# A change to a kernel

A Trainium2 kernel in raw Bass. Each change is traced through the code before it is run; then its result is given, and at the end why.

## The inputs

The reference program's inputs, by name, type and shape:

~~~text
L0_attn_a_x: float32 [16, 256, 128]
L0_attn_a_w_in: float32 [384, 128]
L0_attn_a_b_in: float32 [384]
L0_attn_a_w_out: float32 [128, 128]
L0_attn_a_b_out: float32 [128]
L0_attn_b_W_x: float32 [128, 96]
L0_attn_b_W_dt: float32 [64, 128]
L0_attn_b_b_dt: float32 [128]
L0_attn_b_A_log: float32 [128, 16]
L0_attn_b_D: float32 [128]
L0_attn_b_W_out: float32 [128, 128]
L0_attn_b_b_out: float32 [128]
L0_ffn_gate_w: float32 [128, 8]
L0_ffn_w1: float32 [8, 128, 512]
L0_ffn_w2: float32 [8, 512, 128]
~~~

## The kernel

This version passes the check below. Parts that the changes do not touch are left out, as marked.

~~~python
from contextlib import ExitStack
import concourse.bass as bass
from concourse import mybir
P = 128
F32 = mybir.dt.float32
F32R = mybir.dt.float32r
U32 = mybir.dt.uint32
I32 = mybir.dt.int32
ALU = mybir.AluOpType
ACT = mybir.ActivationFunctionType
AX = mybir.AxisListType
LN_EPS = 1e-5
SCAN_EPS = 1e-12
class Progress:
    def __init__(self, sem, events):
        self.sem, self.events, self.told = sem, events, 0
    def at(self, event, b):
        return self.sem, b * len(self.events) + (self.events.index(event) + 1)
    def done(self, event):
        assert self.events[self.told % len(self.events)] == event, (event, self.events[self.told % len(self.events)])
        self.told += 1
        return self.sem, 1
class Runs:
    def __init__(self, sem, events):
        self.sem, self.events, self.told = sem, events, 0
        self.flat = [(r, e) for r, names in enumerate(events) for e in names]
    def at(self, event, r):
        return self.sem, self.flat.index((r, event)) + 1
    def done(self, event, r):
        assert self.flat[self.told] == (r, event), (self.flat[self.told], r, event)
        self.told += 1
        return self.sem, 1
class Parts:
    def __init__(self, *parts):
        self.parts = parts
    def of(self, event):
        return next(p for p in self.parts if event in p.events)
    def at(self, event, b):
        return self.of(event).at(event, b)
    def done(self, event):
        return self.of(event).done(event)
def moe_hybrid_kernel(nc, x, wqkT, wvT, b_qk, b_v, woT, b_o, W_x, W_dt, b_dt, A_logT, D_skip, W_out, b_out2,
                      gate_w, w1, w2, out):
    NSEQ, L, D = x.shape
    T = L // P
    H = 16
    DH = D // H
    E, _, FF = w1.shape
    FC = FF // P
    R = W_dt.shape[0]
    N = A_logT.shape[0] // D
    SCALE = float(DH) ** -0.5
    assert D == P and T == 2 and FC == 4 and E == 8 and N == 16
    HALVES = 16
    ROUNDS = H
    K = 2
    GROUPS = {1: (4, 4, 4, 4), 2: (6, 4, 3, 2, 1)}
    group_of = {ly: [(g, q) for g, n in enumerate(sizes) for q in range(n)] for ly, sizes in GROUPS.items()}
    GT = {ly: T * max(sizes) for ly, sizes in GROUPS.items()}
    GTM = max(GT.values())
    def slots_of(ly, g):
        return GROUPS[ly][g] * T * K
    def blocks_of(ly, g):
        return (slots_of(ly, g) * P - E) // P + E
    def late(b):
        return b >= LATE
    def last_of_group(ly, b):
        g, q = group_of[ly][b]
        return q == GROUPS[ly][g] - 1
    RUNS = [(1, 0), (1, 1), (1, 2), (1, 3), (2, 0), (2, 1), (2, 2), (2, 3), (2, 4)]
    NBS = [blocks_of(*run) for run in RUNS]
    FIRST = [sum(NBS[:r]) for r in range(len(RUNS))]
    NSLOTS = [slots_of(*run) for run in RUNS]
    NB = max(NBS)
    STORES = [-(-n // 4) for n in NBS]
    SEGS = sorted(set(NSLOTS))
    RING = 6
    ZEROS = 2 * -(-NB // (4 * RING))
    CHUNK = [sum(STORES[:r]) for r in range(len(RUNS))]
# ... lines 80 to 86 stand in the diff
    CHUNKS = T * N * D // 512
    x_v = x.rearrange("b (c p) d -> b p c d", p=P)
    out_v = out.rearrange("b (c p) d -> b p c d", p=P)
    ctx = ExitStack()
    with ctx:
        def sb(name, shape, dt=F32):
            return ctx.enter_context(nc.sbuf_tensor(name, shape, dt))
        def bank(name):
            return ctx.enter_context(nc.psum_tensor(name, [P, 512], F32))
        def sem(name):
            return ctx.enter_context(nc.semaphore(name))
        ident = sb("ident", [P, P])
        upto = sb("upto", [P, P])
        seg = {n: sb(f"seg{n}", [P, E, n]) for n in SEGS}
        thr = sb("thr", [P, E])
        iotab = sb("iotab", [P, NB])
        after = sb("after", [P, P])
        ones = sb("ones", [P, P])
        iota8 = sb("iota8", [P, E])
        tick = sb("tick", [P, 3])
        copy_rows = sb("copy_rows", [P, 4])
        ln_eps = sb("ln_eps", [P, 1])
        scan_eps = sb("scan_eps", [P, 1])
        wqk_s = sb("wqk_s", [P, HG, 2, P])
        wv_s = sb("wv_s", [P, P])
        bqk_s = sb("bqk_s", [P, HG, 2])
        bqk_m = sb("bqk_m", [P, HG, 2])
        bv_s = sb("bv_s", [P, P])
        wo_s = sb("wo_s", [P, P])
        bo_s = sb("bo_s", [P, P])
        wx_s = sb("wx_s", [P, R + 2 * N])
        wdt_s = sb("wdt_s", [R, P])
        bdt_s = sb("bdt_s", [P, P])
        Abc = sb("Abc", [P, N * D])
        D_s = sb("D_s", [P, P])
        wout_s = sb("wout_s", [P, P])
        bout_s = sb("bout_s", [P, P])
        gate_s = sb("gate_s", [P, E])
        X = sb("X", [P, NSEQ, T, P])
        a_st = sb("a_st", [P, T, 6])
        a_mv = sb("a_mv", [P, T, 2])
        a_lv = sb("a_lv", [P, T])
        a_rs = sb("a_rs", [P, T])
        a_xn = sb("a_xn", [P, T, P])
        a_xnT = sb("a_xnT", [P, L])
        qk = sb("qk", [P, HG, 2, L], F32R)
        v_b = sb("v_b", [P, 2, T, P])
        oTs = sb("oTs", [P, L])
        nmx_b = sb("nmx_b", [P, 2, T, H])
        Z_b = sb("Z_b", [P, 2, T, H])
        rz = sb("rz", [P, T, H])
        attsum = sb("attsum", [P, T, H])
        s_st = sb("s_st", [P, T, 6])
        s_mv = sb("s_mv", [P, T, 2])
        s_lv = sb("s_lv", [P, T])
        s_rs = sb("s_rs", [P, T])
        u_s = sb("u_s", [P, T, P])
        uT = sb("uT", [P, L])
        yTs = sb("yTs", [P, L])
        dlrT = sb("dlrT", [R, L])
        bc_b = sb("bc_b", [P, 2, T, 2 * N])
        dneg = sb("dneg", [P, T, P])
        delta = sb("delta", [P, T, P])
        du_b = sb("du_b", [P, 2, T, P])
        Rs_b = sb("Rs_b", [P, 2, T, P])
        SLOTS, REC_SLOTS = 4, 8
        rings = sb("rings", [P, SLOTS + REC_SLOTS, 4 * D])
        Pw = sb("Pw", [P, T, N * D])
        ysum = sb("ysum", [P, 4 * D])
        y_b = sb("y_b", [P, 2, T, P])
        uD_b = sb("uD_b", [P, 2, T, P])
        p_st = sb("p_st", [P, T, 6])
        p_mv = sb("p_mv", [P, T, 2])
        p_lv = sb("p_lv", [P, T])
        p_rs = sb("p_rs", [P, T])
        xnT = {1: sb("p_xnT", [P, L]), 2: sb("q_xnT", [P, L])}
        q_st = sb("q_st", [P, T, 6])
        q_mv = sb("q_mv", [P, T, 2])
        q_lv = sb("q_lv", [P, T])
        q_rs = sb("q_rs", [P, T])
        xnb, top, topi, eb, gbuf, pos, tw = ({} for _ in range(7))
        for ly in (1, 2):
            xnb[ly] = sb(f"xnb{ly}", [P, 2, GT[ly], P])
            top[ly] = sb(f"top{ly}", [P, GT[ly], 8])
            topi[ly] = sb(f"topi{ly}", [P, GT[ly], 8], U32)
            eb[ly] = sb(f"eb{ly}", [P, len(GROUPS[ly]), NB], I32)
            gbuf[ly] = sb(f"gbuf{ly}", [P, 2, T, K, P])
            pos[ly] = sb(f"pos{ly}", [P, len(GROUPS[ly]), GT[ly] * K], U32)
            tw[ly] = sb(f"tw{ly}", [P, len(GROUPS[ly]), GT[ly], K])
# ... lines 176 to 179 left out
        hot_b = sb("hot", [P, E * GTM * K])
# ... lines 181 to 218 left out
        def round_of(half, later=0):
# ... lines 220 to 265 left out
        ROUTE = ["diff", "hot", "sum", "rec", "w", "inc", "gt", "nb", "iend", "ist", "a1", "a2", "a3", "a4", "posf", "pos", "le", "cnt", "eb"]
        prep_dve, prep_act, prep_pe, route_dve, route_act, route_pe, comb_dve = ({} for _ in range(7))
        for ly in (1, 2):
            prep_dve[ly] = Parts(Progress(sem(f"prep{ly}_dve"), ["st0", "stats0", "stats1", "xn0", "xn"]),
                                 Progress(sem(f"prep{ly}_top_dve"), ["top0", "top1", "topi"]))
            prep_act[ly] = Parts(Progress(sem(f"prep{ly}_act"), ["ln", "rstd"]), Progress(sem(f"prep{ly}_xnT_act"), ["xnT"]))
            prep_pe[ly] = Progress(sem(f"prep{ly}_pe"), ["xnT", "lg"])
            route_dve[ly] = Progress(sem(f"route{ly}_dve"), ROUTE)
# ... lines 274 to 287 left out
        def rows_scattered(r):
            return s_scat[r % 2], 16 * sum(NSLOTS[r % 2:r + 1:2])
# ... lines 290 to 294 left out
        def stores_done(r, j):
            return 16 * (sum(len(range(j % 2, s, 2)) for s in STORES[:r]) + j // 2 + 1)
        def all_stored(r, parity):
            return 16 * sum(len(range(parity, s, 2)) for s in STORES[:r + 1])
# ... lines 299 to 307 left out
        def final_at(n, half, later=0):
            return [b for p, h, bs in FINAL for b in bs if (n - p) * HALVES + half - h == later]
        def prepared(n):
            early = tail_s.get(n - 1)
            return [(b, 0) for b in [early] if b is not None and not late(b)] + [(b, 3) for b in [tail_s.get(n)] if b is not None and late(b)]
        def routed(n):
            return [(ly, group_of[ly][b][0]) for ly, b in [(1, tail_a.get(n))] + [(2, b) for b, _ in prepared(n)]
                    if b is not None and last_of_group(ly, b)]
        def last_prepared(n):
            return (prepared(n) or [(None, 0)])[-1][0]
# ... lines 318 to 359 left out
        def _(sp):
# ... lines 361 to 403 left out
            def begin(r):
                ly, g = RUNS[r]
                sp.wait_ge(*route_dve[ly].at("eb", g))
# ... lines 407 to 434 left out
        def _(pool):
# ... lines 436 to 502 left out
            def scan_rest(b):
                pool.wait_ge(*scan_dve.at("u", b))
                if late(b - 2):
                    pool.wait_ge(*late_pe.at("Y7", b - 2 - LATE))
# ... lines 507 to 516 left out
            def scatter_rows(ly, g, n):
                r = RUNS.index((ly, g))
                if n == 0:
                    pool.wait_ge(*route_dve[ly].at("pos", g))
# ... lines 521 to 527 left out
            def gather_rows(ly, b, m):
                g, q = group_of[ly][b]
# ... lines 530 to 538 left out
            def phase(n):
# ... lines 540 to 544 left out
                for half in range(HALVES):
# ... lines 546 to 555 left out
                    if half == 0 and ct is not None and not late(ct):
                        scan_sum(ct, 5)
                    if half == 2 and ct is not None and not late(ct):
                        scan_sum(ct, 6)
                    if half == 4 and ct is not None and not late(ct):
                        scan_sum(ct, 7)
                        scan_skip(ct)
                    if half in (0, 2, 4) and ct is not None and late(ct):
                        late_fold(ct, 5 + half // 2)
                    if half % 2 == 0 and half >= 6 and cm is not None and late(cm):
# ... lines 566 to 568 left out
                    if half in (8, 10, 12) and cm is not None and not late(cm):
# ... lines 570 to 582 left out
        def _(act):
# ... lines 584 to 634 left out
            def scan_L(b, k):
                act.wait_ge(*scan_act.at(f"E{k}", b))
                if late(b - 1):
                    act.wait_ge(*late_pe.at(f"Y{k}", b - 1 - LATE))
# ... lines 639 to 647 left out
            def late_yT(b):
                act.wait_ge(*late_pe.at("Y7", b - LATE))
# ... lines 650 to 653 left out
            def route_exp(ly, g):
                act.wait_ge(*route_dve[ly].at("diff", g))
                n = GROUPS[ly][g] * T
# ... lines 657 to 667 left out
            def phase(n):
                a, at, c, cm, ct = (m.get(n) for m in (head, tail_a, front, middle, tail_s))
                for half in range(HALVES):
# ... lines 671 to 687 left out
                    if half == 6 and ct is not None and late(ct):
                        late_yT(ct)
                    if half == 9 and ct is not None and late(ct):
                        rstd(prep_act[2], prep_dve[2], ct, q_mv, q_lv, q_rs)
                    if at is not None and half == (10 if relaxed(at) else 8):
                        rstd(prep_act[1], prep_dve[1], at, p_mv, p_lv, p_rs)
# ... lines 694 to 701 left out
                    if half == 12 and ct is not None and not late(ct):
                        scan_yT(ct)
                    if half == 14 and ct is not None and not late(ct):
                        rstd(prep_act[2], prep_dve[2], ct, q_mv, q_lv, q_rs)
# ... lines 706 to 728 left out
        def _(dve):
# ... lines 730 to 762 left out
                                                    op1=ALU.subtract)
                last.then_inc(*attn_dve.done(f"qk{g}"))
            def attn_v(b):
                dve.wait_ge(*attn_pe.at("v", b))
                dve.tensor_tensor(v_b[:, b % 2], mp[:, 0:T * P].rearrange("p (c d) -> p c d", c=T),
                                  bv_s[:].unsqueeze(1).broadcast_to([P, T, P]), ALU.add).then_inc(*attn_dve.done("v"))
            def attn_max(b, r):
                dve.wait_ge(*attn_pe.at(f"score{r}", b))
                dve.tensor_reduce(nmx_b[:, b % 2, :, r], sc[round_bank(b, r)][:].rearrange("p (c m) -> p c m", c=T), AX.X, ALU.max,
                                  negate=True).then_inc(*attn_dve.done(f"max{r}"))
            def attn_out(b):
                dve.wait_ge(*attn_act.at(f"exp{ROUNDS - 1}", b))
                dve.reciprocal(rz[:], Z_b[:, b % 2]).then_inc(*attn_dve.done("rz"))
                dve.wait_ge(*attn_dve.at("rz", b))
                dve.tensor_tensor(attsum[:], Z_b[:, b % 2], rz[:], ALU.mult).then_inc(*attn_dve.done("attsum"))
                dve.wait_ge(*attn_dve.at("attsum", b))
                v = v_b[:, b % 2].rearrange("p c (h d) -> p (c h) d", d=DH)
                dve.tensor_tensor(v, v,
                                  attsum[:].rearrange("p c h -> p (c h)").unsqueeze(2).broadcast_to([P, T * H, DH]),
                                  ALU.mult).then_inc(*attn_dve.done("o"))
            def attn_add(b):
                dve.wait_ge(*attn_pe.at("out", b))
                dve.wait_ge(*attn_pool.at("xb", b))
                dve.tensor_tensor(X[:, b], mp[:, 0:T * P].rearrange("p (c d) -> p c d", c=T), X[:, b],
                                  ALU.add).then_inc(*attn_dve.done("x1"))
            def scan_stats(b):
                dve.wait_ge(*comb_dve[1].at("x", b))
                stats(scan_dve, b, s_st, s_mv)
            def scan_norm(b):
                normalise(scan_dve, scan_act, b, s_mv, s_rs, u_s, ("u0", "u"))
            def scan_dpre(b):
                dve.wait_ge(*scan_pe.at("dpre", b))
                dve.tensor_tensor(delta[:], ma[:, 0:T * P].rearrange("p (c d) -> p c d", c=T),
                                  bdt_s[:].unsqueeze(1).broadcast_to([P, T, P]), ALU.add).then_inc(*scan_dve.done("dpre"))
                dve.wait_ge(*scan_dve.at("dpre", b))
                dve.scalar_tensor_tensor(out=dneg[:], in0=delta[:], scalar=-1.0, in1=delta[:], op0=ALU.mult,
                                         op1=ALU.min).then_inc(*scan_dve.done("dneg"))
            def scan_delta(b):
                dve.wait_ge(*scan_act.at("log", b))
                dve.scalar_tensor_tensor(out=delta[:], in0=delta[:], scalar=0.0, in1=dneg[:], op0=ALU.max,
                                         op1=ALU.add).then_inc(*scan_dve.done("delta"))
                dve.wait_ge(*scan_dve.at("delta", b))
                wait_latest(dve, (scan_dve, f"P{CHUNKS - 1}", b - 2))
                dve.tensor_tensor(du_b[:, b % 2], delta[:], u_s[:], ALU.mult).then_inc(*scan_dve.done("du"))
            def scan_inputs(b, k):
                c, _, states = quarter(k)
                bc, du = bc_b[:, b % 2], du_b[:, b % 2]
                dve.wait_ge(*scan_act.at(f"L{k}", b))
                if k == 0:
                    dve.wait_ge(*scan_dve.at("du", b))
                if c == 0:
                    wait_latest(dve, (scan_pe, f"S{k + CHUNKS // T}", b - 1))
                for n in states:
                    e = exp_slot(k)[:, (n % 4) * D:(n % 4 + 1) * D]
                    last = dve.scalar_tensor_tensor(out=Pw[:, c, n * D:(n + 1) * D], in0=e, scalar=bc[:, c, n:n + 1], in1=du[:, c, :], op0=ALU.mult, op1=ALU.mult)
                last.then_inc(*scan_dve.done(f"P{k}"))
            def scan_weigh(b, k):
                c, _, states = quarter(k)
                bc = bc_b[:, b % 2]
                dve.wait_ge(*scan_pe.at(f"S{k}", b))
                dve.wait_ge(*scan_act.at(f"r{k}", b))
                for n in states:
                    s = slice((n % 4) * D, (n % 4 + 1) * D)
                    last = dve.scalar_tensor_tensor(out=rec_slot(k)[:, s], in0=sc[2 + k % 2][:, s], scalar=bc[:, c, N + n:N + n + 1],
                                                    in1=rec_slot(k)[:, s], op0=ALU.mult, op1=ALU.mult)
                last.then_inc(*scan_dve.done(f"X{k}"))
            def scan_add(b):
                dve.wait_ge(*(late_pe.at("out", b - LATE) if late(b) else scan_pe.at("out", b)))
                dve.wait_ge(*scan_pool.at("xb", b))
                o = late_bank[b % 2][:, L:L + T * P] if late(b) else ma[:, 0:T * P]
                dve.tensor_tensor(X[:, b], o.rearrange("p (c d) -> p c d", c=T), X[:, b],
                                  ALU.add).then_inc(*scan_dve.done("x3"))
            def prep_stats(ly, b):
                dve.wait_ge(*(attn_dve.at("x1", b) if ly == 1 else scan_dve.at("x3", b)))
                stats(prep_dve[ly], b, *((p_st, p_mv) if ly == 1 else (q_st, q_mv)))
            def prep_norm(ly, b):
                g, q = group_of[ly][b]
                if q == 0 and g >= 2:
                    dve.wait_ge(*rows_scattered(RUNS.index((ly, g - 2))))
                normalise(prep_dve[ly], prep_act[ly], b, *((p_mv, p_rs) if ly == 1 else (q_mv, q_rs)), xnb[ly][:, g % 2, q * T:(q + 1) * T], ("xn0", "xn"))
# ... lines 843 to 848 stand in the diff
                dve.wait_ge(*pr.at("top1", b))
                dve.memset(tick[:, 2:3], 0.0)
                for c in range(T):
                    last = dve.max_index(topi[ly][:, q * T + c, :], top[ly][:, q * T + c, :], mp[:, L + c * E:L + (c + 1) * E])
                last.then_inc(*pr.done("topi"))
            def route_hot(ly, g):
                ro = route_dve[ly]
                dve.wait_ge(*prep_dve[ly].at("topi", sum(GROUPS[ly][:g + 1]) - 1))
                n = GROUPS[ly][g] * T
                dve.tensor_tensor(tdiff[:, 0:n], top[ly][:, 0:n, 0:K], top[ly][:, 0:n, 0:1].broadcast_to([P, n, K]),
                                  ALU.subtract).then_inc(*ro.done("diff"))
                dve.tensor_tensor(by_expert(hot_b, ly, g).rearrange("p e (c k) -> p e c k", k=K),
                                  topi[ly][:, 0:n, 0:K].unsqueeze(1).broadcast_to([P, E, n, K]),
                                  iota8[:].unsqueeze(2).unsqueeze(3).broadcast_to([P, E, n, K]), ALU.is_equal).then_inc(*ro.done("hot"))
            def route_weights(ly, g):
                ro = route_dve[ly]
                dve.wait_ge(*route_act[ly].at("texp", g))
                n = GROUPS[ly][g] * T
                dve.tensor_reduce(tsum[:, 0:n], texp[:, 0:n], AX.X, ALU.add).then_inc(*ro.done("sum"))
                dve.wait_ge(*ro.at("sum", g))
                dve.reciprocal(trec[:, 0:n], tsum[:, 0:n]).then_inc(*ro.done("rec"))
                dve.wait_ge(*ro.at("rec", g))
                dve.tensor_tensor(tw[ly][:, g, 0:n], texp[:, 0:n], trec[:, 0:n].unsqueeze(2).broadcast_to([P, n, K]),
                                  ALU.mult).then_inc(*ro.done("w"))
            def route_slots(ly, g):
                ro = route_dve[ly]
                w = slots_of(ly, g)
                n = E * w
                pre, tot = (mp[:, o:o + n].rearrange("p (e j) -> p e j", e=E) for o in (0, n))
                inc, rk = by_expert(inc_b, ly, g), by_expert(rk_b, ly, g)
                dve.wait_ge(*route_pe[ly].at("cnt", g))
                dve.tensor_tensor_scan(inc_b[:, 0:n], seg[w][:].rearrange("p e j -> p (e j)"), mp[:, n:2 * n],
                                       0.0, ALU.mult, ALU.add).then_inc(*ro.done("inc"))
                dve.wait_ge(*ro.at("inc", g))
                dve.tensor_tensor(gt[:], inc[:, :, w - 1:w].broadcast_to([P, E, E]), thr[:].unsqueeze(1).broadcast_to([P, E, E]),
                                  ALU.is_gt).then_inc(*ro.done("gt"))
                dve.wait_ge(*ro.at("gt", g))
                dve.tensor_reduce(nb[:], gt[:], AX.X, ALU.add).then_inc(*ro.done("nb"))
                dve.wait_ge(*ro.at("nb", g))
                dve.tensor_tensor_scan(iend[:], ones[:, 0:E], nb[:], 0.0, ALU.mult, ALU.add).then_inc(*ro.done("iend"))
                dve.wait_ge(*ro.at("iend", g))
                dve.tensor_tensor(ist[:], iend[:], nb[:], ALU.subtract).then_inc(*ro.done("ist"))
                dve.tensor_tensor(rk, tot, inc, ALU.subtract).then_inc(*ro.done("a1"))
                dve.wait_ge(*ro.at("a1", g))
                dve.tensor_tensor(rk, pre, rk, ALU.subtract).then_inc(*ro.done("a2"))
                dve.wait_ge(*ro.at("a2", g))
                dve.scalar_tensor_tensor(out=rk, in0=ist[:].unsqueeze(2).broadcast_to([P, E, w]), scalar=float(P), in1=rk,
                                         op0=ALU.mult, op1=ALU.add).then_inc(*ro.done("a3"))
            def route_rows(ly, g):
                ro = route_dve[ly]
                w = slots_of(ly, g)
                hot, rk = by_expert(hot_b, ly, g), by_expert(rk_b, ly, g)
                dve.wait_ge(*ro.at("a3", g))
                dve.tensor_tensor(rk, rk, hot, ALU.mult).then_inc(*ro.done("a4"))
                dve.wait_ge(*ro.at("a4", g))
                dve.tensor_reduce(posf[:, 0:w], rk.rearrange("p e j -> p j e"), AX.X, ALU.add).then_inc(*ro.done("posf"))
                dve.wait_ge(*ro.at("posf", g))
                dve.tensor_scalar(pos[ly][:, g, 0:w], posf[:, 0:w], -1.0, None, ALU.add).then_inc(*ro.done("pos"))
                dve.tensor_tensor(le[:], iend[:].unsqueeze(1).broadcast_to([P, NB, E]), iotab[:].unsqueeze(2).broadcast_to([P, NB, E]),
                                  ALU.is_le).then_inc(*ro.done("le"))
                dve.wait_ge(*ro.at("le", g))
                dve.tensor_reduce(cnt[:], le[:], AX.X, ALU.add).then_inc(*ro.done("cnt"))
                dve.wait_ge(*ro.at("cnt", g))
                dve.tensor_scalar(eb[ly][:, g], cnt[:], float(E - 1), None, ALU.min).then_inc(*ro.done("eb"))
            def combine(ly, b):
                cd, (g, q) = comb_dve[ly], group_of[ly][b]
                dve.wait_ge(s_g[ly, b % 2], 16 * T * K * (b // 2 + 1))
                dve.wait_ge(*(attn_dve.at("x1", b) if ly == 1 else scan_dve.at("x3", b)))
                for k in range(K):
                    if k:
                        dve.wait_ge(*cd.at("k0", b))
                    for c in range(T):
                        last = dve.scalar_tensor_tensor(out=X[:, b, c], in0=gbuf[ly][:, b % 2, c, k], scalar=tw[ly][:, g, q * T + c, k:k + 1],
                                                        in1=X[:, b, c], op0=ALU.mult, op1=ALU.add)
                    last.then_inc(*cd.done("k0" if k == 0 else "x"))
            def block_xT(r, b):
                dve.wait_ge(*run_pe.at(f"T{b}", r))
                dve.tensor_copy(xT[:, b % 2], hb[b % 2][:, 0:P]).then_inc(*run_dve.done(f"xT{b}", r))
            def block_out(r, b):
                j = b // 4
                dve.wait_ge(*run_pe.at(f"dn{b}", r))
                if b % 4 == 0 and (r or j >= 2):
                    dve.wait_ge(s_yg[j % 2], stores_done(r, j) - 16)
                o = (b % 4) * P
                dve.tensor_copy(eos[:, j % 2, o:o + P], hb[b % 2][:, 0:P]).then_inc(*run_dve.done(f"o{b}", r))
            def run_half(n, half):
                for r, j in turns(n, half):
                    for b in pair(r, j):
                        block_xT(r, b)
            def run_outs(n, half):
                for r, j in turns(n, half):
                    for b in pair(r, j - 1):
                        block_out(r, b)
            def phase(n):
                a, at, c, cm, ct = (m.get(n) for m in (head, tail_a, front, middle, tail_s))
                for half in range(HALVES):
                    if half == 0 and a == 0:
                        attn_stats(0)
                        attn_norm(0)
                    if half == 1 and c is not None:
                        combine(1, c)
                        scan_stats(c)
                    for g in qk_groups(a, half, "dve") if a is not None else []:
                        attn_qk(a, g)
                    if half == 3 and c is not None:
                        scan_norm(c)
                    if half == 5 and a is not None:
                        attn_v(a)
                    if half == 4 and at is not None:
                        attn_out(at)
                    if at is not None and half == (9 if relaxed(at) else 7):
                        attn_add(at)
                        prep_stats(1, at)
                    if half == 8 and c is not None:
                        scan_dpre(c)
                    if half == 8 and n + 1 in head:
                        attn_stats(head[n + 1])
                    if at is not None and half == (11 if relaxed(at) else 9):
                        prep_norm(1, at)
                    if half == 8 and ct is not None and late(ct):
                        scan_add(ct)
                        prep_stats(2, ct)
                    if half == 10 and ct is not None and late(ct):
                        prep_norm(2, ct)
                    for b, later in prepared(n):
                        if half == (13 if later else 9):
                            prep_top(2, b)
                    if half == 10 and c is not None:
                        scan_delta(c)
                    if half == 10 and n + 1 in head:
                        attn_norm(head[n + 1])
                    if at is not None and half == (15 if relaxed(at) else 13):
                        prep_top(1, at)
                    if half == 13 and ct is not None and not late(ct):
# ... lines 983 to 989 stand in the diff
                            route_slots(ly, g)
                        if half == 15:
                            route_rows(ly, g)
                    if half == 15 and ct is not None and not late(ct):
                        prep_norm(2, ct)
                    run_outs(n, half)
                    if half % 2 == 1 and cm is not None:
                        scan_inputs(cm, half // 2)
                    if half % 2 == 0 and half >= 4 and cm is not None:
                        scan_weigh(cm, half // 2 - 2)
                    if half in (0, 2) and ct is not None:
                        scan_weigh(ct, 6 + half // 2)
                    if a is not None and round_of(half) >= 0:
                        attn_max(a, round_of(half))
                    if at is not None and round_of(half) + HALVES in rounds:
                        attn_max(at, round_of(half) + HALVES)
                    run_half(n, half)
                    for b in final_at(n, half, 6):
                        combine(2, b)
            run(phase)
        @block.tensor
        def _(pe):
            pe.wait_ge(c_pool, CONSTS)
            pe.wait_ge(w_attn, W_ATTN)
            pe.wait_ge(c_dve, 5)
            pe.wait_ge(w_scan, W_SCAN)
            pe.wait_ge(w_gate, 16)
            def transposes(dst, src, progress, event):
                for c in range(T):
                    last = pe.transpose(dst[:, c * P:(c + 1) * P], src[:, c, :], ident[:])
                last.then_inc(*progress.done(event))
            def ma_free(n):
                if n - 1 in tail_s and not late(tail_s[n - 1]):
                    pe.wait_ge(*scan_dve.at("x3", tail_s[n - 1]))
                elif n - 1 in front:
                    pe.wait_ge(*scan_act.at("R", front[n - 1]))
                elif n - 1 in head:
                    pe.wait_ge(*attn_dve.at("qk3", head[n - 1]))
            def mp_free(n):
                b, c = tail_a.get(n - 1), last_prepared(n - 1)
                if routed(n - 1):
                    ly, g = routed(n - 1)[-1]
                    pe.wait_ge(*route_dve[ly].at("a2", g))
                elif b is not None:
                    pe.wait_ge(*prep_dve[1].at("topi", b))
                elif c is not None:
                    pe.wait_ge(*prep_dve[2].at("topi", c))
                elif n - 1 in head:
                    pe.wait_ge(*attn_dve.at("v", head[n - 1]))
            def token_products(dst, srcT, w, progress, event):
                for c in range(T):
                    last = pe.matmul(dst[:, c * P:(c + 1) * P], srcT[:, c * P:(c + 1) * P], w[:], start=True, stop=True)
                last.then_inc(*progress.done(event))
            def attn_xnT(n, b):
                ma_free(n)
                pe.wait_ge(*attn_dve.at("xn", b))
                transposes(ma, a_xn, attn_pe, "xnT")
            def attn_qk(n, b, g):
                if g == 0:
                    pe.wait_ge(*attn_act.at("xnT", b))
                elif alone(b):
                    pe.wait_ge(*attn_dve.at(f"qk{g - 1}", b))
                elif g == 1:
                    mp_free(n)
                else:
                    pe.wait_ge(*attn_dve.at(f"qk{g - 2}", b))
                for w in range(2):
                    last = pe.matmul(qk_bank(b, g)[:, w * L:(w + 1) * L], wqk_s[:, g, w, :], a_xnT[:], start=True, stop=True)
                last.then_inc(*attn_pe.done(f"qk{g}"))
            def attn_v(n, b):
                if alone(b):
                    mp_free(n)
                else:
                    pe.wait_ge(*attn_dve.at(f"qk{HG - 1}", b))
                token_products(mp, a_xnT, wv_s, attn_pe, "v")
            def attn_scores(b, rs):
                for r in rs:
                    if r % HG == 0:
                        pe.wait_ge(*attn_dve.at(f"qk{r // HG}", b))
                    if user_before(b, r):
# ... lines 1070 to 1095 left out
                transposes(ma, u_s, scan_pe, "uT")
            def scan_xdbl(b):
                pe.wait_ge(*scan_act.at("uT", b))
                pe.matmul(ma[0:R, 0:L], wx_s[:, 0:R], uT[:], start=True, stop=True)
                for c in range(T):
                    o = L + c * 2 * N
                    last = pe.matmul(ma[:, o:o + 2 * N], uT[:, c * P:(c + 1) * P], wx_s[:, R:R + 2 * N], start=True, stop=True)
                last.then_inc(*scan_pe.done("xdbl"))
            def scan_dpre(b):
                pe.wait_ge(*scan_act.at("bc", b))
                token_products(ma, dlrT, wdt_s, scan_pe, "dpre")
            def scan_R(b):
                pe.wait_ge(*scan_dve.at("delta", b))
                pe.matmul(ma[:, 0:P], after[:], delta[:, 0, :], start=True, stop=False)
                pe.matmul(ma[:, 0:P], ones[:], delta[:, 1, :], start=False, stop=True)
                pe.matmul(ma[:, P:2 * P], after[:], delta[:, 1, :], start=True, stop=True).then_inc(*scan_pe.done("R"))
            def scan_sums(b, k):
                c, s, _ = quarter(k)
                pe.wait_ge(*scan_dve.at(f"P{k}", b))
                if k >= 2:
                    pe.wait_ge(*scan_dve.at(f"X{k - 2}", b))
                elif b:
                    pe.wait_ge(*scan_dve.at(f"X{k + CHUNKS - 2}", b - 1))
                else:
                    before, last = bank_users[2 + k][-1]
                    pe.wait_ge(*attn_act.at(f"exp{last}", before))
                products = [(upto, Pw[:, c, s])]
                if c == 1:
                    products += [(ones, Pw[:, 0, s])]
                for m, (w, v) in enumerate(products):
                    last = pe.matmul(sc[2 + k % 2][:], w[:], v, start=(m == 0), stop=(m == len(products) - 1))
                last.then_inc(*scan_pe.done(f"S{k}"))
            def late_sum(b, k):
                c = k // 4
                y = late_bank[b % 2][:, c * P:(c + 1) * P]
                if k == 0:
                    if late(b - 2):
                        pe.wait_ge(*scan_dve.at("x3", b - 2))
                    else:
                        pe.wait_ge(*attn_act.at(f"exp{ROUNDS - 1}", NSEQ - 1))
                if k % 4 == 0:
                    pe.wait_ge(*scan_pool.at("uD", b))
                    pe.matmul(y, uD_b[:, b % 2, c], ident[:], start=True, stop=False)
                pe.wait_ge(*late_pool.at(f"F{k}", b - LATE))
                for n in range(2):
                    last = pe.matmul(y, rec_slot(k)[:, n * D:(n + 1) * D], ident[:], start=False, stop=(k % 4 == 3 and n == 1))
                last.then_inc(*late_pe.done(f"Y{k}"))
            def late_proj(b):
                pe.wait_ge(*late_act.at("yT", b - LATE))
                token_products(late_bank[b % 2][:, L:L + T * P], yTs, wout_s, late_pe, "out")
            def scan_yT(n, b):
                if n in front:
                    pe.wait_ge(*scan_act.at("R", front[n]))
                elif n in head:
                    pe.wait_ge(*attn_dve.at("qk2", head[n]))
                else:
                    ma_free(n)
                pe.wait_ge(*scan_pool.at("yD", b))
                transposes(ma, y_b[:, b % 2], scan_pe, "yT")
            def scan_proj(b):
                pe.wait_ge(*scan_act.at("yT", b))
                token_products(ma, yTs, wout_s, scan_pe, "out")
            def prep_xnT(n, ly, b):
                if ly == 1:
                    if prepared(n):
                        pe.wait_ge(*prep_dve[2].at("topi", prepared(n)[0][0]))
                elif len(prepared(n)) == 2 and b == prepared(n)[1][0]:
                    pe.wait_ge(*prep_dve[2].at("topi", b - 1))
                elif n in tail_a:
                    pe.wait_ge(*attn_dve.at("x1", tail_a[n]))
                else:
                    mp_free(n)
                pe.wait_ge(*prep_dve[ly].at("xn", b))
                g, q = group_of[ly][b]
                transposes(mp, xnb[ly][:, g % 2, q * T:(q + 1) * T], prep_pe[ly], "xnT")
            def prep_logits(ly, b):
                pe.wait_ge(*prep_act[ly].at("xnT", b))
                for c in range(T):
                    last = pe.matmul(mp[:, L + c * E:L + (c + 1) * E], xnT[ly][:, c * P:(c + 1) * P], gate_s[:], start=True, stop=True)
                last.then_inc(*prep_pe[ly].done("lg"))
# ... lines 1176 to 1181 stand in the diff
                pe.matmul(mp[:, 0:w], upto[:], h, start=True, stop=True)
                pe.matmul(mp[:, w:2 * w], ones[:], h, start=True, stop=True).then_inc(*route_pe[ly].done("cnt"))
            def block_T(r, b):
                if b % 4 == 0:
                    pe.wait_ge(*stage_loaded(r, b // 4))
                if b >= 2:
                    pe.wait_ge(*run_dve.at(f"o{b - 2}", r))
                elif r:
                    last = NBS[r - 1]
                    pe.wait_ge(*run_dve.at(f"o{last - 2 + (b + last) % 2}", r - 1))
                pe.transpose(hb[b % 2][:, 0:P], stage[:, stage_slot(r, b)], ident[:]).then_inc(*run_pe.done(f"T{b}", r))
            def block_up(r, b):
                n = FIRST[r] + b
                pe.wait_ge(*run_dve.at(f"xT{b}", r))
                pe.wait_ge(w_ring[n % WR], 16 * (n // WR + 1))
                for k in range(FC):
                    f = slice(k * P, (k + 1) * P)
                    last = pe.matmul(hb[b % 2][:, f], wring[:, n % WR, 0, f], xT[:, b % 2], start=True, stop=True)
                last.then_inc(*run_pe.done(f"up{b}", r))
            def block_down(r, b):
                n = FIRST[r] + b
                pe.wait_ge(*run_act.at(f"h{b}", r))
                for k in range(FC):
                    f = slice(k * P, (k + 1) * P)
                    last = pe.matmul(hb[b % 2][:, 0:P], hid[:, b % 2, f], wring[:, n % WR, 1, f], start=(k == 0), stop=(k == FC - 1))
                last.then_inc(*run_pe.done(f"dn{b}", r))
            def run_downs(n, half):
                for r, j in turns(n, half):
                    for b in pair(r, j - 1):
                        block_down(r, b)
            def run_half(n, half):
                for r, j in turns(n, half):
                    for b in pair(r, j):
                        block_T(r, b)
                for r, j in ups(n, half):
                    for b in pair(r, j):
                        block_up(r, b)
            def phase(n):
                a, at, c, cm, ct = (m.get(n) for m in (head, tail_a, front, middle, tail_s))
                for half in range(HALVES):
                    if half == 0 and a is not None:
                        attn_xnT(n, a)
                    for g in qk_groups(a, half, "pe") if a is not None else []:
                        attn_qk(n, a, g)
                    if a is not None and half == (4 if alone(a) else 5):
                        attn_v(n, a)
                    if half == 5 and c is not None:
                        scan_uT(n, c)
                    if half == 6 and at is not None:
                        attn_oT(n, at)
                    if half == 6 and c is not None:
                        scan_xdbl(c)
                    if at is not None and half == (8 if relaxed(at) else 7):
                        attn_proj(at)
                    if half == 8 and c is not None:
                        scan_dpre(c)
                    if half == 7 and ct is not None and late(ct):
                        late_proj(ct)
                    for b, later in prepared(n):
                        if half == 8 + later:
                            prep_xnT(n, 2, b)
                        if half == 9 + later:
                            prep_logits(2, b)
                    if half == 11 and c is not None:
                        scan_R(c)
                    if at is not None and half == (12 if relaxed(at) else 11):
                        prep_xnT(n, 1, at)
                    if at is not None and half == (14 if relaxed(at) else 12):
                        prep_logits(1, at)
                    if half == 12 and ct is not None and not late(ct):
                        scan_yT(n, ct)
                    if half == 13 and ct is not None and not late(ct):
                        scan_proj(ct)
                    if half == 14:
                        for ly, g in routed(n):
                            route_counts(n, ly, g)
                    run_downs(n, half)
                    if half == 1 and ct is not None:
                        scan_sums(ct, 7)
                    if half % 2 == 1 and half > 1 and cm is not None:
                        scan_sums(cm, half // 2 - 1)
                    if half in (0, 2, 4) and ct is not None and late(ct):
                        late_sum(ct, 4 + half // 2)
                    if half == 5 and ct is not None and late(ct):
                        late_sum(ct, 7)
                    if half % 2 == 0 and half >= 8 and cm is not None and late(cm):
# ... lines 1268 to 1315 left out
~~~

## The check

Each version is built for the chip and then run in the instruction-level simulator with its race detector on. The run must end, and the outputs must be finite and agree with the reference within bounds. A version can fail by a data race, a semaphore race, a deadlock, NaN or inf, wrong values, a read of memory that it has not written, or a refusal by the build. The simulator fills memory that was never written with NaN and refuses most reads of bytes that still belong to an earlier tile.

## Change 1, to the kernel above

~~~diff
--- before.py
+++ after.py
@@ -80,7 +80,7 @@
     EARLY = [RUNS.index(run) for run in ((2, 1), (2, 3), (2, 4))]
     WR = 4
     SCAN_FIRST = 9
-    LATE = 7
+    LATE = 6
     CONSTS = 6 + 2 * E + NB + 1 + 2 * len(SEGS) + 3
     HG = 4
     LOW_COPY = (2, 1)
@@ -843,6 +843,8 @@
             def prep_top(ly, b):
                 pr, q = prep_dve[ly], group_of[ly][b][1]
                 dve.wait_ge(*prep_pe[ly].at("lg", b))
+                if q == 0 and group_of[ly][b][0]:
+                    dve.wait_ge(*route_dve[ly].at("hot", group_of[ly][b][0] - 1))
                 dve.memset(tick[:, 1:2], 0.0)
                 for c in range(T):
                     dve.max(top[ly][:, q * T + c, :], mp[:, L + c * E:L + (c + 1) * E]).then_inc(*pr.done(f"top{c}"))
@@ -983,7 +985,7 @@
                         scan_add(ct)
                         prep_stats(2, ct)
                     for ly, g in routed(n):
-                        if half == 13:
+                        if half == (12 if ly == 2 and not late(sum(GROUPS[ly][:g + 1]) - 1) else 13):
                             route_hot(ly, g)
                         if half == 14:
                             route_weights(ly, g)
@@ -1176,6 +1178,8 @@
             def route_counts(n, ly, g):
                 if ly == 2 and n in tail_a:
                     pe.wait_ge(*prep_dve[1].at("topi", tail_a[n]))
+                if ly == 2:
+                    pe.wait_ge(*prep_dve[2].at("topi", last_prepared(n)))
                 pe.wait_ge(*route_dve[ly].at("hot", g))
                 w = E * slots_of(ly, g)
                 h = hot_b[:, 0:w]
~~~

### Trace

1. The hunks, in order.
 - `LATE` 7→6: sequence 6 moves from the early path (`ma`, `scan_yT`) to the late path (`late_bank[0]`, `late_*` semaphores).
 - `prep_top`: at `q == 0`, group ≥ 1, a DVE wait on `route_dve[ly]` "hot" of the previous group, ahead of writes to `top`/`topi`.
 - `phase` on DVE: `route_hot` runs in half 12 for a layer-2 group whose last sequence is early.
 - `route_counts` on PE: for layer 2, a wait on `prep_dve[2]` "topi" of `last_prepared(n)` before `mp` is overwritten.

2. Groups. `GROUPS[2]` is (6,4,3,2,1), so group 0 holds 0..5 and 6 is group 1, q=0. Call n the phase with `tail_s[n]` = 6. Taking `tail_s` as one sequence per phase (its construction is left out), `prepared(n)` was [(5,0)] and is now [(5,0),(6,3)]. In phase n+1 it was [(6,0),(7,3)] and is now [(7,3)]. `routed(n)` still gives (2,0), from b=5.

3. Does `prep_top(2,6)` overwrite `top`/`topi` before group 0 reads them? Both sequences 0 and 6 use rows 0:2. For g=0, `late(6 - 1)` is false, so `route_hot(2,0)` runs in half 12. `prep_top(2,6)` runs in half 13 and waits for value 0*19+2 = 2, which needs both "diff" and "hot", the only printed DVE readers of `top` and `topi`. The read-before-overwrite order is closed by a semaphore.

4. Can that wait block DVE on its own later work? At b=6 the producer is one half earlier. For b=10, `route_hot(2,1)` ran at half 13 with b=9, a phase earlier. Groups 3 and 4 do likewise. In layer 1, b=4, 8 and 12 follow the previous group's routing by a phase. No self-wait arises.

5. `route_hot(2,0)` needs topi of 5: `prep_top(2,5)` is at half 9, before 12. It rewrites `hot_b` and `tdiff`; earlier routing's PE reads precede the "cnt" that DVE waited for in `route_slots`, and the last printed `hot` read is DVE's own "a4", waited on in `route_rows`. ACT's `tdiff` read precedes "texp", waited on in `route_weights`.

6. Does `route_counts(2,0)` destroy logits of 6? w = 8*24 = 192, so it writes `mp` columns 0:384, over logits at 256:272. The new wait is topi of 6, value 6*3+3 = 21, from DVE half 13. PE issues `prep_logits(2,6)` at half 12, before the count at half 14, so the chain is lg → topi → cnt with no cycle.

7. Is 5's use of `mp` finished before 6's transposes? PE half 11 takes the branch `len(prepared(n)) == 2 and b == prepared(n)[1][0]` and waits topi 5 (DVE half 9). It also waits xn of 6 (DVE half 10, rstd on ACT half 9, stats on DVE half 8). In phase n+1, `mp_free` sees `routed(n)` and waits "a2" of group 0, after both `pre` and `tot` were read.

8. The late chain for 6 in phase n: folds F5..F7 in Pool halves 0, 2, 4; Y7 on PE half 5; `late_yT` ACT half 6; `late_proj` PE half 7; `scan_add` DVE half 8. Each step is issued no earlier than its input.

9. `late_bank[0]`: `late_sum(6,0)` has `late(4)` false and waits `exp15` of the last sequence; `late_sum(7,0)` does the same; `late_sum(8,0)` waits x3 of 6. Could the earlier phase block? DVE `attn_out` at half 4 of `tail_a` needs the same exp, and these sums start at half 8 of the middle phase. Which bank `late_bank` names is left out.

10. `ma`: `ma_free(n + 1)` now skips x3 of 6 and waits "R" of the front sequence. Sequence 6 no longer touches `ma`, and 5's x3 is waited for in phase n. `scan_rest(8)` and `scan_L(7,k)` now wait Y7 and Yk of 6, indexed `b - LATE` = 0, consistent with `late_sum`.

11. `xnb[2]` half 1 is first used by group 1, whose previous user does not exist. Group 0's scatter reads half 0. `tail_a` ordering in phase n rests on unprinted dicts.

12. Weighing: the riskiest access is the overwrite of `top`/`topi` row 0 by sequence 6, closed by the "hot" wait; next is the `mp` overwrite, closed by the topi wait. The printed lines show no unmet order or cycle. The forecast is a pass, with residual doubt on the left-out bank and phase tables.

Verdict before the run: it passes the check (chance of passing: 77 in 100).

### Result

The version passed the check.

## Why change 1 passed

A near version failed with a data race:

~~~text
RaceCondition: Single-core race (core 0)
READ(topi2) without proper synchronization with prior op WRITE(topi2) which is DVE instruction #1727, but this READ is only synchronized with DVE instructions through #1725.
Prior Instruction I-10853 : DVE MaxIndex out=[dt.uint32@topi2_set:[[96, 128], [1, 8]]] in=[dt.float32@top2_set:[[96, 128], [1, 8]], dt.float32@prep_bank_set+256:[[512, 128], [1, 8]]] 
Current Instruction I-10857 : DVE TensorTensor out=[dt.float32@hot_set:[[192, 128], [1, 192]]] in=[dt.uint32@topi2_set:[[96, 128], [0, 8], [8, 12], [1, 2]], dt.float32@iota8_set:[[8, 128], [1, 8], [0, 12], [0, 2]]] op=AluOpType.is_equal  update:S[route2_dve]++1
~~~

From that version to this one:

~~~diff
--- before.py
+++ after.py
@@ -844,4 +844,6 @@
                 pr, q = prep_dve[ly], group_of[ly][b][1]
                 dve.wait_ge(*prep_pe[ly].at("lg", b))
+                if q == 0 and group_of[ly][b][0]:
+                    dve.wait_ge(*route_dve[ly].at("hot", group_of[ly][b][0] - 1))
                 dve.memset(tick[:, 1:2], 0.0)
                 for c in range(T):
@@ -984,5 +986,5 @@
                         prep_stats(2, ct)
                     for ly, g in routed(n):
-                        if half == 13:
+                        if half == (12 if ly == 2 and not late(sum(GROUPS[ly][:g + 1]) - 1) else 13):
                             route_hot(ly, g)
                         if half == 14:
@@ -1177,4 +1179,6 @@
                 if ly == 2 and n in tail_a:
                     pe.wait_ge(*prep_dve[1].at("topi", tail_a[n]))
+                if ly == 2:
+                    pe.wait_ge(*prep_dve[2].at("topi", last_prepared(n)))
                 pe.wait_ge(*route_dve[ly].at("hot", g))
                 w = E * slots_of(ly, g)
~~~

With `LATE = 6`, sequence 6 is prepared in the phase that routes group 0 of layer 2. Sequences 0 and 6 both have q = 0, so `prep_top(2, 6)` rewrites rows 0:2 of `top[2]` and `topi[2]`, the rows `route_hot(2, 0)` reads over 12 rows.

In the near version both fell in half 13, and `prepared` precedes `routed` in the loop. The message shows it: a `MaxIndex` writes `topi2` row 0, then the `is_equal` into `hot` reads the first 2 entries of each of 12 rows, ordered only through #1725, short of #1727. The read waits for "topi" of `sum(GROUPS[ly][:g + 1]) - 1`, sequence 5; nothing orders it after sequence 6's `max_index`. That the pair is sequence 6 against group 0 is likely: the message gives no sequence number, but 12 rows fit only group 0. Ordered, that read would take sequence 6's experts for sequence 0's.

In the passing version `route_hot` for an early layer-2 group runs in half 12, and `prep_top` waits for "hot" of group 0, so the old rows are read before they are overwritten. The "topi" wait in `route_counts` keeps `mp` columns 0:384 from overwriting sequence 6's logits at 256:272 before DVE has read them.

The deciding rule is in the message: a read must be synchronized with the prior write. The skill's VectorE page likewise says that the DRAIN does not make a same-engine read-after-write safe.

On a chip. No chip run of this version is shown, and a pass in the simulator leaves that open.

The trace in hindsight. Step 3 decided it: the shared rows 0:2, halves 12 and 13, and value 2 for "hot" all recount right. Step 6's 192, 384 and 21 hold too. Two statements are false, without harm to the forecast. Step 3 calls "diff" and "hot" the only printed DVE readers of `top` and `topi`, but `max_index` in `prep_top` reads `top` too; for sequences 0 to 5 it comes before the "topi" that `route_hot` waits for. Step 10 says that sequence 6 no longer touches `ma`, but `scan_xdbl`, `scan_dpre` and `scan_R` still write `ma` for it; only its "yT" and "out" products have moved. Step 2 assumed one sequence per phase in `tail_s`, step 9 left the bank's name open, and step 11 rested on dicts not printed; the pass settles these for the simulator. Step 5's clearing of `hot_b` and `tdiff` covers only printed readers, and the pass reports no race there either.

To carry over. When a change moves an item of the next group into the phase that routes the current one, check which rows of shared buffers both use, and whether the reader is issued first and the new writer waits for it.
